# A change to a kernel

A Trainium2 kernel in raw Bass. Each change is traced through the code before it is run; then its result is given, and at the end why.

## The inputs

From the reference program:

~~~python
kernel_name = 'mk_hybrid_d2_jaxref_r8_4de81f'
~~~

The reference program's inputs, by name, type and shape:

~~~text
L0_attn_a_x: float32 [8, 256, 128]
L0_attn_a_W_r: float32 [128, 128]
L0_attn_a_b_r: float32 [128]
L0_attn_a_W_k: float32 [128, 128]
L0_attn_a_b_k: float32 [128]
L0_attn_a_W_v: float32 [128, 128]
L0_attn_a_b_v: float32 [128]
L0_attn_a_W_g: float32 [128, 128]
L0_attn_a_b_g: float32 [128]
L0_attn_a_W_o: float32 [128, 128]
L0_attn_a_b_o: float32 [128]
L0_attn_a_decay: float32 [16, 1, 1]
L0_attn_a_eta: float32 [16, 1, 1]
L0_attn_a_time_mix_r: float32 [1, 1, 128]
L0_attn_a_time_mix_k: float32 [1, 1, 128]
L0_attn_a_time_mix_v: float32 [1, 1, 128]
L0_attn_a_time_mix_g: float32 [1, 1, 128]
L0_attn_a_gn_weight: float32 [128]
L0_attn_a_gn_bias: float32 [128]
L0_attn_b_Wq: float32 [128, 512]
L0_attn_b_bq: float32 [512]
L0_attn_b_Wk: float32 [128, 128]
L0_attn_b_bk: float32 [128]
L0_attn_b_Wv: float32 [128, 512]
L0_attn_b_bv: float32 [512]
L0_attn_b_sink_scalars: float32 [64, 1, 1]
L0_attn_b_v_nulls: float32 [64, 8]
L0_attn_b_Wo: float32 [128, 128]
L0_attn_b_bo: float32 [128]
L0_ffn_Wqkv: float32 [6, 128, 3072]
L0_ffn_q_scale: float32 [6, 64]
L0_ffn_k_scale: float32 [6, 64]
L0_ffn_Wo: float32 [6, 1024, 128]
L0_ffn_ln_g: float32 [6, 128]
L0_ffn_ln_b: float32 [6, 128]
L0_ffn_W1: float32 [6, 128, 682]
L0_ffn_b1: float32 [6, 682]
L0_ffn_W2: float32 [6, 341, 128]
L0_ffn_b2: float32 [6, 128]
L1_attn_a_Wz: float32 [128, 128]
L1_attn_a_bz: float32 [128]
L1_attn_a_Wza: float32 [128, 128]
L1_attn_a_bza: float32 [128]
L1_attn_a_Wy: float32 [128, 128]
L1_attn_a_by: float32 [128]
L1_attn_a_Wya: float32 [128, 128]
L1_attn_a_bya: float32 [128]
L1_attn_a_norm_w: float32 [128]
L1_attn_a_lc_re: float32 [128]
L1_attn_a_lc_im: float32 [128]
L1_attn_b_wq: float32 [128, 128]
L1_attn_b_wk: float32 [128, 128]
L1_attn_b_wv: float32 [128, 128]
L1_attn_b_wo: float32 [128, 128]
L1_ffn_Wq: float32 [128, 128]
L1_ffn_Wk: float32 [128, 128]
L1_ffn_Wv: float32 [128, 128]
L1_ffn_Wo: float32 [128, 128]
L1_ffn_Wff: float32 [128, 128]
~~~

## The kernel

This version passes the check below. Parts that the changes do not touch are left out, as marked.

~~~python
from contextlib import ExitStack
import numpy as np
import concourse.bass as bass
from concourse import mybir
F32 = mybir.dt.float32
BF16 = mybir.dt.bfloat16
ALU = mybir.AluOpType
ACT = mybir.ActivationFunctionType
AX_X = mybir.AxisListType.X
ds = bass.ds
P = 128
B, T, C = 8, 256, 128
N = B * T
CH = 512
NCH = N // CH
DEPTH, FH, FD = 6, 16, 64
WIN = 32
INNER = FH * FD
PAIRS = FH // 2
DI = int(C * 4 * 2 / 3)
DIM = [min(P, DI - P * m) for m in range(-(-DI // P))]
UNITS_IN_BODY = 2
TILES = 2 * UNITS_IN_BODY
BODIES = B // UNITS_IN_BODY
NEG = -1.0e30
INPUTS = {}
def nth(turn, per_turn, j):
    return turn * per_turn + j + 1
def rotary_constants():
# ... lines 30 to 36 left out
    scale = base[None, :] ** power[:, None]
    scale = np.concatenate([scale, scale], -1)
# ... lines 39 to 49 left out
    first = m.copy()
# ... lines 51 to 83 left out
def program(nc, d, out, parts=ALL):
    ctx = ExitStack()
    with ctx:
# ... lines 87 to 95 left out
            def take(self, cols):
                got = arena[:, self.at:self.at + cols]
                self.at += cols
                assert self.at <= arena_cols, self.at
                return got
        XO = sb("XO", N)
        XN = sb("XN", N)
# ... lines 103 to 105 left out
        PS = ctx.enter_context(nc.psum_tensor("PS", [P, 8, CH], F32))
# ... lines 107 to 127 left out
        KT = [attn.take(PAIRS * (WIN + T)).rearrange("p (m t) -> p m t", m=PAIRS) for _ in range(UNITS_IN_BODY)]
        V = [attn.take(INNER) for _ in range(TILES)]
# ... lines 130 to 153 left out
        ln_scaled = sem("ln_scaled")
# ... lines 155 to 195 left out
        def wait_alone(eng, semaphore, count):
            if not isinstance(count, int):
                count = eng.compute_val(count)
            eng.wait_ge(phase_end, 0)
            eng.wait_ge(semaphore, count)
# ... lines 201 to 258 left out
        def ln_vector(dve, n, src, dst, gain=None):
# ... lines 260 to 262 left out
            def scale(c):
# ... lines 264 to 289 left out
        def fa_tensor(pe, call, n0):
# ... lines 291 to 326 left out
            def scores(g, tt, s):
                uu, par = divmod(tt, 2)
                if s == 0:
                    wait_alone(pe, turned_copied, nth(g, TURN_PER, place_qk(tt, 3)) + 2)
                    wait_alone(pe, mask_ready, nth(g, TILES, tt))
                for m in range(PAIRS):
                    for w in range(4):
                        at = par * P + w * WIN
                        last = pe.matmul(PS[w * WIN:(w + 1) * WIN, SCORE + s, m * FD:(m + 1) * FD],
                                         qT[s * FD:(s + 1) * FD, m, w * WIN:(w + 1) * WIN],
                                         KT[uu % 2][s * FD:(s + 1) * FD, m, at:at + 2 * WIN],
                                         start=False, stop=True, skip_group_check=True)
                last.then_inc(scores_ready, 1)
# ... lines 340 to 348 left out
            def heads(g, tt, half, final):
                par = tt % 2
                if half == 0:
                    pe.wait_ge(turned_copied, nth(g, TURN_PER, place_probs(tt, 1, final)) + 2)
                    pe.wait_ge(o_copied, nth(g, HEAD_PER, head_index(tt, 1)))
                    wait_alone(pe, vw_ready[par], nth(g, 2, tt // 2) * (16 * VW_COPIES[par]))
                for m in range(half * PAIRS // 2, (half + 1) * PAIRS // 2):
                    for w in range(4):
                        for s in range(2):
                            rows = slice(s * FD, (s + 1) * FD)
                            at = (m // 2) * P + w * WIN
                            last = pe.matmul(PS[(m % 2) * FD:(m % 2 + 1) * FD, HEAD + head_index(tt, s) % 2, at:at + WIN],
                                             VW[par][rows, w, m * FD:(m + 1) * FD], PT[rows, m, w * WIN:(w + 1) * WIN],
                                             start=True, stop=True)
                            if m == PAIRS - 1 and w == 3:
                                last.then_inc(o_ready, 1)
            def project(run, b, uu, half):
                g = run * BODIES + b
                n = 5 * uu + 4
                if half == 0:
                    if b == 0 and uu == 0:
                        pe.wait_ge(wo_loaded, (run + 1) * LOADS_WO)
                    pe.wait_ge(o_copied, nth(g, HEAD_PER, n))
                else:
                    pe.wait_ge(o_copied, nth(g, HEAD_PER, n - 1) + 2)
                for m in range(half * PAIRS // 2, (half + 1) * PAIRS // 2):
                    last = pe.matmul(PS[:, HEAD + n % 2, 0:T], Wo[:, m, :], AT[uu][:, m, :],
                                     start=(m == 0), stop=(m == PAIRS - 1))
                if half == 1:
                    last.then_inc(o_ready, 1)
# ... lines 379 to 630 left out
        def fa_scalar(act, call, n0):
# ... lines 632 to 662 left out
            def copy_turned(g, tt, c):
# ... lines 664 to 667 left out
                to = qT[:, m, :] if c < 2 else KT[uu % 2][:, m, WIN + par * P:WIN + (par + 1) * P]
                act.activation(to, PS[:, TURN + n % 2, :].rearrange("p (m t) -> p m t", m=4), ACT.Copy)\
                   .then_inc(turned_copied, 1)
            def exps(g, tt):
                act.wait_ge(scores_read, nth(g, TILES, tt) + 1)
                act.activation(E, sm, ACT.Exp).then_inc(exp_ready, 1)
            def write_mask(g, tt):
                S = PS[:, SCORE:SCORE + 2, :].rearrange("p s (m e) -> p (s m) e", e=FD)
# ... lines 676 to 691 left out
            def copy_projected(g, uu):
                n = 5 * uu + 4
                act.wait_ge(o_ready, nth(g, HEAD_PER, n))
                act.wait_ge(stream_added, nth(g, UNITS_IN_BODY, uu))
                act.activation(ysb, PS[:, HEAD + n % 2, 0:T], ACT.Copy).then_inc(o_copied, 1)
            M = len(DIM)
            def shift(g, b):
                at = (b - 1) % BODIES * CH
                act.wait_ge(stream_added, nth(g - 1, UNITS_IN_BODY, 1) + 1)
                act.activation(fx[0:64, :], XT[0:64, at:at + CH], ACT.Copy)
                act.activation(fx[64:128, :].rearrange("p (b t) -> p b t", t=T)[:, :, 1:T],
                               XT[64:128, at:at + CH].rearrange("p (b t) -> p b t", t=T)[:, :, 0:T - 1], ACT.Copy)\
                   .then_inc(shifted, 1)
# ... lines 705 to 712 left out
            def copy_gate(g, m, bank):
                act.wait_ge(up_ready, nth(g - 1, 2 * M, m))
                act.activation(gl[0:DIM[m], m, :], PS[0:DIM[m], QKV + bank, :], ACT.Identity,
                               bias=fvec[0:DIM[m], 3 + m:4 + m]).then_inc(gate_copied, 1)
# ... lines 717 to 800 left out
        def fa_vector(dve, call, n0):
            h3 = lambda a: a.rearrange("p (h e) -> p h e", e=FD)
            def softmax_shift(g, tt):
                S = PS[:, SCORE:SCORE + 2, :].rearrange("p s (m e) -> p (s m) e", e=FD)
# ... lines 805 to 809 left out
            def softmax_norm(g, tt, probs_turned):
# ... lines 811 to 816 left out
                rc = sst[:, 2, :].rearrange("p (s m o) -> p s m o", s=2, o=1).broadcast_to([P, 2, PAIRS, FD])
# ... lines 818 to 832 left out
            def add_stream(g, b, uu):
                at = slice((b * UNITS_IN_BODY + uu) * T, (b * UNITS_IN_BODY + uu + 1) * T)
# ... lines 835 to 848 left out
            def gated(g, m, bank):
                rows = slice(0, DIM[m])
# ... lines 851 to 854 left out
            def add_down(g, b, j, bank):
                at = (b - 1) % BODIES * CH + j * T
# ... lines 857 to 904 left out
        def fa_gpsimd(pool, call):
# ... lines 906 to 912 left out
            def rotate(g, tt, qk_turned):
                par = tt % 2
                for k in range(2):
                    part = slice(k * INNER, (k + 1) * INNER)
                    heads = lambda a: a[:, part].rearrange("p (h e) -> p h e", e=FD)
# ... lines 918 to 921 left out
                    halves = lambda a: a.rearrange("p h (s e) -> p h s e", s=2)
# ... lines 923 to 969 left out
        def ffn_sync(sp, call, K):
# ... lines 971 to 987 left out
            def windows(g, tt, first):
# ... lines 989 to 992 left out
                for w in range(4):
                    for half in range(2):
                        at = w + half - 1
                        if at < 0 and par == 0:
                            continue
                        fr = V[tt][at * WIN:(at + 1) * WIN, :] if at >= 0 else V[tt - 1][3 * WIN:4 * WIN, :]
                        for s in range(2):
                            rows = slice(s * FD + half * WIN, s * FD + (half + 1) * WIN)
# ... lines 1001 to 1210 left out
        def a0_scalar(act, n0):
# ... lines 1212 to 1218 left out
            for k in range(4):
                for c in range(NCH):
                    act.wait_ge(s_proj, k * NCH + c + 1)
                    bank = PS[:, (k % 2) * 4 + c, :]
                    to = chunk(a0_out[:, k * N:(k + 1) * N], c) if k < 3 else chunk(a0_G, c)
                    act.activation(to, bank, ACT.Sigmoid if k in (0, 3) else ACT.Identity,
                                   bias=a0_vec[:, 4 + k:5 + k]).then_inc(s_act, 1)
# ... lines 1226 to 1229 left out
            act.activation(a0_rn, a0_rn, ACT.Exp, bias=eps[:, 1:2], scale=-0.5).then_inc(s_rn, 1)
            act.wait_ge(s_unit, 5)
            with act.Fori(0, T // STEPS) as turn:
                for q in range(STEPS):
# ... lines 1234 to 1240 left out
                    act.activation(a0_small[:, 1:2], a0_small[:, 0:1], ACT.Ln, bias=eps[:, 3:4],
                                   scale=1.0 / MAX_NORM2).then_inc(scan_norm, 1)
# ... lines 1243 to 1245 left out
                    act.activation(a0_F[:, ds(g + 1, 1)], a0_small[:, 2:3], ACT.Exp, scale=-0.5).then_inc(scan_norm, 1)
            act.wait_ge(s_stat, 9)
            act.activation(a0_small[:, 42:43], a0_small[:, 41:42], ACT.Ln, bias=eps[:, 0:1]).then_inc(s_rn, 1)
            act.wait_ge(s_rn, 3)
            act.activation(a0_small[:, 43:44], a0_small[:, 42:43], ACT.Exp, scale=-0.5).then_inc(s_rn, 1)
        def a0_tensor(pe, n0):
            ln_tensor(pe, n0, XO)
            for k in range(4):
                pe.wait_ge(s_mix, k + 1)
                for c in range(NCH):
                    if k >= 2:
                        pe.wait_ge(s_act, (k - 2) * NCH + c + 1)
                    if k == 0 and c == 0:
                        pe.wait_ge(ln_scaled, (n0 + 1) * NCH)
# ... lines 1260 to 1298 left out
        def a1_tensor(pe, n0):
            ln_tensor(pe, n0, XO)
            pe.wait_ge(a1_loaded, 16 * 6)
            pe.wait_ge(ln_scaled, (n0 + 1) * NCH)
            for k in range(3):
                for c in range(NCH):
                    if k == 2:
                        pe.wait_ge(a1_gate, c + 1)
                    pe.matmul(PS[:, (k % 2) * 4 + c, :], a1_w[k], chunk(XN, c), start=True, stop=True)\
# ... lines 1308 to 1314 left out
        def a1_scalar(act, n0):
            ln_scalar(act, n0)
            for k, of in ((0, 0), (1, 2)):
                for c in range(NCH):
# ... lines 1319 to 1321 left out
                    act.activation(chunk(a1_S, c), PS[:, c, :], ACT.Sigmoid, bias=a1_vec[:, of:of + 1])\
                       .then_inc(a1_sigmoid, 1)
            log_exp_tables(act)
            for c in range(NCH):
# ... lines 1326 to 1329 left out
                act.activation(chunk(a1_S, c), PS[:, 4 + c, :], ACT.Ln, bias=eps[:, 2:3]).then_inc(a1_log, 1)
                act.wait_ge(a1_log, c + 1)
                act.activation(chunk(a1_S, c), chunk(a1_S, c), ACT.Exp, scale=-0.5).then_inc(a1_rms, 1)
        def a1_vector(dve, n0):
            ln_vector(dve, n0, XO, XN)
# ... lines 1335 to 1352 left out
            for k in range(2):
                table_of = lambda j: a1_tab[:, j:j + 1, :].broadcast_to([P, B, T])
# ... lines 1355 to 1362 left out
            cross = a1_cross.rearrange("p (o t) -> p o t", o=1).broadcast_to([P, CH // T, T])
# ... lines 1364 to 1379 left out
                dve.wait_ge(a1_y, c + 1)
                dve.tensor_tensor(chunk(XO, c), chunk(XO, c), chunk(a1_GY, c), ALU.add)
        SMALL = 16
        GROUPS, HEADS_IN_GROUP, GROUP = 4, 4, 32
        PAIRS8 = SMALL // 2
        hd = Space(0)
        hd_w = [hd.take(C) for _ in range(5)]
        hd_only = hd.take(HEADS_IN_GROUP)
        hd_x = hd.take(T)
        hd_q = hd.take(T)
        hd_k = hd.take(T)
        hd_m = [hd.take(T) for _ in range(HEADS_IN_GROUP)]
# ... lines 1392 to 1399 stand in the diff
        hd_y = hd.take(N)
        hd_loaded = sem("hd_loaded")
        hd_zeroed = sem("hd_zeroed")
        hd_entered = sem("hd_entered")
        hd_proj = sem("hd_proj")
        hd_projected = sem("hd_projected")
        hd_masked = sem("hd_masked")
        hd_scores = sem("hd_scores")
        hd_max = sem("hd_max")
        hd_bias = sem("hd_bias")
        hd_exp = sem("hd_exp")
        hd_recip = sem("hd_recip")
        hd_v_ready = sem("hd_v_ready")
        hd_out = sem("hd_out")
        hd_copied = sem("hd_copied")
        tail_lin = sem("tail_lin")
        tail_sq = sem("tail_sq")
        tail_sum = sem("tail_sum")
        tail_floor = sem("tail_floor")
        tail_log = sem("tail_log")
        tail_rn = sem("tail_rn")
        tail_z = sem("tail_z")
        tail_gelu = sem("tail_gelu")
        MIX_SCALE = float(1.0 / np.sqrt(np.float32(C)))
        def head_of(u, s):
            return 2 * (u % 2) + s, u // 2
        def mix_sync(sp):
# ... lines 1427 to 1478 stand in the diff
                    if k == 0 and c == 0:
                        pe.wait_ge(hd_copied, (run + 1) * B + 1)
                    if k == 1:
                        pe.wait_ge(tail_z, nth(n - 1, NCH, c))
                    pe.matmul(PS[:, c, :], hd_w[3 + k], chunk(hd_Z, c), start=True, stop=True).then_inc(tail_lin, 1)
# ... lines 1484 to 1528 stand in the diff
                    act.wait_ge(tail_lin, nth(n, NCH, c))
                    act.activation(chunk(hd_sq, c), PS[:, c, :], ACT.Square).then_inc(tail_sq, 1)
                for c in range(NCH):
                    act.wait_ge(tail_floor, nth(n, NCH, c))
                    act.activation(chunk(hd_rn, c), chunk(hd_rn, c), ACT.Ln, scale=float(C * 2 ** 24)).then_inc(tail_log, 1)
                    act.wait_ge(tail_log, nth(n, NCH, c))
                    act.activation(chunk(hd_rn, c), chunk(hd_rn, c), ACT.Exp, bias=eps[:, 1:2], scale=-0.5)\
                       .then_inc(tail_rn, 1)
# ... lines 1537 to 1586 stand in the diff
                    dve.wait_ge(tail_sum, nth(n, NCH, c))
                    dve.tensor_scalar(chunk(hd_rn, c), PS[:, 4 + c, :], 1e-24 / C, None, ALU.max).then_inc(tail_floor, 1)
                for c in range(NCH):
                    dve.wait_ge(tail_rn, nth(n, NCH, c))
                    dve.tensor_tensor(chunk(hd_Z, c), PS[:, c, :], chunk(hd_rn, c), ALU.mult).then_inc(tail_z, 1)
# ... lines 1592 to 1597 stand in the diff
        BLOCKS = 3 * P
        b1_s = [b1.take(2 * BLOCKS).rearrange("p (h j) -> p h j", h=2) for _ in range(2)]
        b1_e = [b1.take(2 * BLOCKS).rearrange("p (h j) -> p h j", h=2) for _ in range(2)]
        b1_t = [b1.take(2 * BLOCKS).rearrange("p (h j) -> p h j", h=2) for _ in range(2)]
        b1_added = sem("b1_added")
        b1_max = sem("b1_max")
        b1_sum = sem("b1_sum")
        b1_probs = sem("b1_probs")
        b1_turned = sem("b1_turned")
        b1_copied = sem("b1_copied")
        b1_lin = sem("b1_lin")
        B1_SCALE = float(1.0 / np.sqrt(8.0))
        ROW_BLOCKS = ((0, P), (P, BLOCKS))
        def b1_sync(sp):
            for k, name in enumerate(("wq", "wk", "wv", "wo")):
                sp.dma_start(hd_w[k], d[f"b1_{name}"]).then_inc(hd_loaded, 16)
            sp.dma_start(hd_only, d["c_only"]).then_inc(hd_loaded, 16)
            sp.dma_start(b1_mask, d["c_causal"]).then_inc(hd_loaded, 16)
        def b1_tensor(pe, run, n0):
            ln_tensor(pe, n0, XO)
            wait_alone(pe, hd_loaded, 16 * 6 * (run + 1))
            def project(g):
                pe.wait_ge(hd_entered, g + 1)
                for k in range(2):
                    last = pe.matmul(PS[:, 7, k * T:(k + 1) * T], hd_w[k], hd_x, start=True, stop=True)
                last.then_inc(hd_proj, 1)
            def batch(g, b, final):
                def scores(u):
                    if u >= 2:
                        wait_alone(pe, b1_added, nth(b, 2 * PAIRS8, 2 * (u - 2) + 1))
                    for q, lo, hi in ((0, 0, P), (P, P, BLOCKS)):
                        for s in range(2):
                            grp, v = head_of(u, s)
                            rows = slice(grp * GROUP, (grp + 1) * GROUP)
                            last = pe.matmul(PS[:, (u % 2) * 2 + s, lo:hi], hd_m[v][rows, q:q + P], b1_ks[rows, lo:hi],
                                             start=True, stop=True)
                    last.then_inc(hd_scores, 1)
                def turn(u):
# ... lines 1636 to 1638 left out
                    for s in range(2):
                        for k, at in enumerate((0, 2, 1)):
                            last = pe.transpose(PS[:, 4 + s, at * P:(at + 1) * P],
                                                b1_e[u % 2][:, s, k * P:(k + 1) * P], ident[:])
                    last.then_inc(b1_turned, 1)
                def heads(u):
                    pe.wait_ge(b1_copied, nth(b, PAIRS8, u))
                    if u == 0:
                        pe.wait_ge(hd_v_ready, (g + 1) * PAIRS8)
                    for t, q, lo, hi in ((0, 0, 0, T), (1, P, T, BLOCKS)):
                        for s in range(2):
                            grp, v = head_of(u, s)
                            rows = slice(grp * GROUP, (grp + 1) * GROUP)
                            at = grp * VGROUP + v * GROUP
                            last = pe.matmul(PS[rows, 6, q:T], hd_vm[:, t, at:at + GROUP], b1_t[u % 2][:, s, lo:hi],
                                             start=(v == 0 and t == 0), stop=(v == HEADS_IN_GROUP - 1 and t == 1),
                                             skip_group_check=True)
                    last.then_inc(hd_out, 1)
                wait_alone(pe, hd_masked, (g + 1) * HEADS_IN_GROUP)
                wait_alone(pe, hd_projected, g * 3 + 2)
                for t in range(2):
                    last = pe.matmul(PS[:, 7, t * C:(t + 1) * C], hd_x[:, t * P:(t + 1) * P], hd_w[2], start=True, stop=True)
                last.then_inc(hd_proj, 1)
                scores(0)
                scores(1)
                for u in range(PAIRS8):
                    if u + 2 < PAIRS8:
                        scores(u + 2)
                    turn(u)
                    if u > 0:
                        heads(u - 1)
                    if u == PAIRS8 - 3 and not final:
                        project(g + 1)
                heads(PAIRS8 - 1)
            project(run * B + 1)
            with pe.Fori(0, B - 1) as b:
                batch(run * B + b + 1, b, False)
            batch(run * B + B, B - 1, True)
            pe.wait_ge(hd_copied, (run + 1) * B + 1)
            for c in range(NCH):
                pe.matmul(PS[:, c, :], hd_w[3], chunk(hd_Z, c), start=True, stop=True).then_inc(b1_lin, 1)
        def b1_scalar(act, run, n0):
            ln_scalar(act, n0)
            wait_alone(act, ln_scaled, (n0 + 1) * NCH)
            def enter(g, b):
                act.wait_ge(hd_proj, g * 2)
                act.activation(hd_x, XN[:, ds(b * T, T)], ACT.Copy).then_inc(hd_entered, 1)
            def copy_projected(g):
                act.wait_ge(hd_proj, g * 2 + 1)
                act.wait_ge(hd_scores, g * PAIRS8)
                act.activation(b1_ks[:, 0:T], PS[:, 7, T:2 * T], ACT.Copy)
                act.activation(b1_ks[:, T:T + P], PS[:, 7, T:T + P], ACT.Copy).then_inc(hd_projected, 1)
                act.wait_ge(hd_masked, g * HEADS_IN_GROUP)
                act.activation(hd_q, PS[:, 7, 0:T], ACT.Copy).then_inc(hd_projected, 1)
            def batch(g, b, final):
                act.wait_ge(hd_proj, g * 2 + 2)
                act.wait_ge(hd_v_ready, g * PAIRS8)
                act.activation(hd_v, PS[:, 7, 0:2 * C].rearrange("p (t n) -> p t n", t=2), ACT.Copy)\
                   .then_inc(hd_projected, 1)
                if not final:
                    enter(g + 1, b + 1)
                def copy(u):
                    act.wait_ge(b1_turned, nth(b, PAIRS8, u))
                    if u >= 2:
                        act.wait_ge(hd_out, nth(g, PAIRS8, u - 2))
                    act.activation(b1_t[u % 2], PS[:, 4:6, 0:BLOCKS], ACT.Copy).then_inc(b1_copied, 1)
                for u in range(PAIRS8):
                    act.wait_ge(hd_bias, nth(g, PAIRS8, u))
                    if u >= 2:
                        act.wait_ge(b1_turned, nth(b, PAIRS8, u - 2))
                    for s in range(2):
                        for t, (lo, hi) in enumerate(ROW_BLOCKS):
                            st = hd_st[u % 2]
                            last = act.activation(b1_e[u % 2][:, s, lo:hi], b1_s[u % 2][:, s, lo:hi], ACT.Exp,
                                                  bias=st[:, 4 + 2 * t + s:5 + 2 * t + s], scale=B1_SCALE,
                                                  accum_out=st[:, 8 + 2 * t + s:9 + 2 * t + s])
                    last.then_inc(hd_exp, 1)
# ... lines 1716 to 1720 left out
                act.wait_ge(hd_out, (g + 1) * PAIRS8)
                act.activation(hd_Z[:, ds(b * T, T)], PS[:, 6, 0:T], ACT.Copy).then_inc(hd_copied, 1)
# ... lines 1723 to 1727 left out
        def b1_vector(dve, run, n0):
            ln_vector(dve, n0, XO, XN)
            dve.memset(hd_vm, 0.0).then_inc(hd_zeroed, 1)
            wait_alone(dve, hd_loaded, 16 * 6 * (run + 1))
            wait_alone(dve, hd_zeroed, run + 1)
            def mask(g):
                dve.wait_ge(hd_projected, g * 3 + 2)
                dve.wait_ge(hd_scores, g * PAIRS8)
                for v in range(HEADS_IN_GROUP):
                    dve.tensor_scalar(hd_m[v], hd_q, hd_only[:, v:v + 1], None, ALU.mult).then_inc(hd_masked, 1)
            def batch(g, b, final):
                dve.wait_ge(hd_projected, g * 3 + 3)
                dve.wait_ge(hd_out, g * PAIRS8)
                for t in range(2):
                    to = hd_vm[:, t, :].rearrange("p (h x) -> p h x", x=40)[:, :, 0:8]
                    last = dve.tensor_copy(to, hd_v[:, t, :].rearrange("p (h x) -> p h x", x=8))
                last.then_inc(hd_v_ready, PAIRS8)
                def shift(u):
                    st, S = hd_st[u % 2], b1_s[u % 2]
                    dve.wait_ge(hd_scores, nth(g, PAIRS8, u))
                    if u >= 2:
                        dve.wait_ge(hd_exp, nth(g, PAIRS8, u - 2))
                    banks = PS[:, (u % 2) * 2:(u % 2) * 2 + 2, :]
                    mask = b1_mask.rearrange("p (o j) -> p o j", o=1).broadcast_to([P, 2, 2 * P])
                    dve.tensor_copy(S[:, :, 2 * P:BLOCKS], banks[:, :, 2 * P:BLOCKS]).then_inc(b1_added, 1)
                    dve.tensor_tensor(S[:, :, 0:2 * P], banks[:, :, 0:2 * P], mask, ALU.add).then_inc(b1_added, 1)
                    dve.wait_ge(b1_added, nth(b, 2 * PAIRS8, 2 * u + 1))
                    for t, (lo, hi) in enumerate(ROW_BLOCKS):
                        dve.tensor_reduce(st[:, 2 * t:2 * t + 2], S[:, :, lo:hi], AX_X, ALU.max)\
                           .then_inc(hd_max if t else b1_max, 1)
                    dve.wait_ge(b1_max, nth(b, PAIRS8, u))
                    dve.wait_ge(hd_max, nth(g, PAIRS8, u))
                    dve.tensor_scalar(st[:, 4:8], st[:, 0:4], -B1_SCALE, None, ALU.mult).then_inc(hd_bias, 1)
                def normalise(u):
                    st, e = hd_st[u % 2], b1_e[u % 2]
# ... lines 1763 to 1786 left out
        BR, BH = 4, 16
        UNITS = BH
        PAIRS_B0 = UNITS // 2
        STAGES = UNITS // 4
# ... lines 1791 to 1868 left out
        def b0_tensor(pe, n0):
# ... lines 1870 to 1889 left out
            def scores(b, par, i):
                p, k = divmod(i, 3)
                n = p // 2
                rows_of = lambda s: slice((2 * (p % 2) + s) * 32, (2 * (p % 2) + s + 1) * 32)
                if i % CHUNKS == 0:
                    wait_alone(pe, b0_entered, nth(b, 2, 2 * (i // CHUNKS) + 1))
                if i % 6 == 0:
                    wait_alone(pe, b0_km, nth(b, STAGES, n))
                wait_alone(pe, b0_soft, nth(b, CHUNKS, i - 3) + 3)
                kt, qt = BLOCK_KEYS[k]
                for s in range(2):
                    last = pe.matmul(PS[:, 2 * k + s, :], b0_KM[n % 2][rows_of(s), kt * P:(kt + 1) * P],
                                     b0_qb[(par + i // CHUNKS) % 2][rows_of(s), :, qt * P:(qt + 1) * P],
                                     start=True, stop=True)
                last.then_inc(b0_scores, 1)
            def heads(b, par, p):
                pe.wait_ge(b0_evac, nth(b, PAIRS_B0, p - 1) + 1)
                for u in (2 * p, 2 * p + 1):
                    h0 = head_of_unit(u) * BR
                    half = (u % 2) * T
                    pe.wait_ge(b0_masked, nth(b, UNITS, u))
                    w = b0_w[:, u % 8, :].rearrange("p (k r j) -> p k r j", k=3, r=BR)
                    value = lambda kt, r: b0_vb[par][:, kt * VROW + (h0 + r) * 9:kt * VROW + (h0 + r) * 9 + 32]
                    for r in range(BR):
                        pe.matmul(PS[r * 32:(r + 1) * 32, 6, half:half + T], value(0, r), w[:, 0:3:2, r, :],
                                  start=True, stop=False, skip_group_check=True)
                    for r in range(BR):
                        last = pe.matmul(PS[r * 32:(r + 1) * 32, 6, half + P:half + T], value(1, r), w[:, 1, r, :],
                                         start=False, stop=True, skip_group_check=True)
                last.then_inc(b0_out, 1)
# ... lines 1920 to 1991 left out
        def b0_vector(dve, n0):
# ... lines 1993 to 2000 left out
            for c in range(NCH):
                for j in range(PAIRS_QK):
                    n = ITEMS * c + 2 * j
                    to = chunk(b0_Q[:, j, :], c) if j < BR else chunk(b0_K, c)
# ... lines 2005 to 2034 left out
            def masked_keys(b, n):
                at = (b + n // STAGES) * T
# ... lines 2037 to 2051 left out
            def context(b, p):
# ... lines 2053 to 2057 left out
                X = b0_ctx.rearrange("p (s q r e) -> p s q r e", s=2, q=2, e=8)
# ... lines 2059 to 2071 left out
                for q in range(2):
                    to = CT5[:, ds(b * 2 + q, 1), g2:g2 + 2, v, :].rearrange("p o s e -> p (o s) e")
# ... lines 2074 to 2127 left out
        K, n0, run, plan, calls = 1, 0, 0, [], {"ffn": 0, "mix": 0}
        for part in parts:
# ... lines 2130 to 2137 left out
        def _(sp):
# ... lines 2139 to 2155 left out
        def _(pe):
            load_tensor(pe)
            meet(pe, 1)
            for part, K, n0, call, run in plan:
# ... lines 2160 to 2168 left out
                if part == "mix":
# ... lines 2170 to 2175 left out
        def _(act):
            act.sem_inc(qkv_copied, 2)
            act.sem_inc(turned_copied, 2)
            act.sem_inc(o_copied, 2)
            act.sem_inc(b0_out, 4)
            act.sem_inc(scan_norm, 4)
            for semaphore, of_batch in ((hd_entered, 1), (hd_proj, 2), (hd_projected, 3), (hd_scores, PAIRS8),
                                        (hd_exp, PAIRS8), (hd_out, PAIRS8), (hd_copied, 1)):
                act.sem_inc(semaphore, of_batch)
            load_scalar(act)
            meet(act, 1)
            for part, K, n0, call, run in plan:
# ... lines 2188 to 2196 left out
                if part == "mix":
# ... lines 2198 to 2203 left out
        def _(dve):
            dve.sem_inc(scores_read, 1)
            dve.sem_inc(b0_soft, 3)
            dve.sem_inc(b0_evac, 1)
            dve.sem_inc(b0_turned, 2)
            dve.sem_inc(b0_done, 1)
            dve.sem_inc(t1_ready, 3)
            dve.sem_inc(t2_ready, 3)
            dve.sem_inc(norm2_own, 1)
            for semaphore, of_batch in ((hd_masked, HEADS_IN_GROUP), (hd_max, PAIRS8), (hd_bias, PAIRS8),
                                        (hd_recip, PAIRS8), (hd_v_ready, PAIRS8)):
                dve.sem_inc(semaphore, of_batch)
            dve.sem_inc(stream_added, 1)
            dve.sem_inc(down_added, 8)
            meet(dve, 1)
            for part, K, n0, call, run in plan:
# ... lines 2220 to 2227 left out
                    a1_vector(dve, n0)
                if part == "mix":
                    mix_vector(dve, run, call, n0)
                if part == "attn_b1":
                    b1_vector(dve, run, n0)
                meet(dve, K + 1)
        @block.gpsimd
        def _(pool):
            meet(pool, 1)
            for part, K, n0, call, run in plan:
                if part == "ffn":
                    ffn_gpsimd(pool, call, K, n0)
# ... lines 2240 to 2245 stand in the diff
    d = {k: a[k] for k in ("L0_attn_a_x", "L0_ffn_Wqkv", "L0_ffn_Wo", "L0_ffn_W1", "L0_ffn_W2")}
    b1 = a["L0_ffn_b1"]
    vectors = np.zeros((DEPTH, P, 9), np.float32)
    vectors[:, :, 0] = a["L0_ffn_ln_g"]
    vectors[:, :, 1] = a["L0_ffn_ln_b"]
    vectors[:, :, 2] = a["L0_ffn_b2"]
    for m, rows in enumerate(DIM):
        vectors[:, :rows, 3 + m] = b1[:, DI + P * m:DI + P * m + rows]
        vectors[:, :rows, 6 + m] = b1[:, P * m:P * m + rows]
    d["ffn_vectors"] = vectors
    q, k = a["L0_ffn_q_scale"], a["L0_ffn_k_scale"]
    d["ffn_scales"] = np.concatenate([q, k, np.roll(q, FD // 2, 1), np.roll(k, FD // 2, 1)], 1)
# ... lines 2258 to 2260 left out
    for k, name in enumerate("rkvg"):
        v[:, k] = a[f"L0_attn_a_time_mix_{name}"].reshape(C)
# ... lines 2263 to 2276 left out
    order = np.arange(C).reshape(16, 4, 2).transpose(0, 2, 1).reshape(-1)
    swapped = order.reshape(16, 2, 4)[:, ::-1].reshape(-1)
    Wq, bq = a["L0_attn_b_Wq"].reshape(C, 4, C), a["L0_attn_b_bq"].reshape(4, C)
    d["b0_Wq"] = np.stack([Wq[:, :, order], Wq[:, :, swapped]], 2).reshape(C, 8 * C)
# ... lines 2281 to 2283 left out
    v[:, 0:8] = np.stack([bq[:, order], bq[:, swapped]], 1).reshape(8, C).T
    v[:, 8], v[:, 9], v[:, 10] = bk[order], bk[swapped], a["L0_attn_b_bo"]
    d["b0_vectors"] = v
    by_head = lambda m: m.reshape(-1, 4, 16, 8).transpose(0, 2, 1, 3).reshape(-1, 4 * C)
# ... lines 2288 to 2292 left out
def kernel(**inputs):
# ... lines 2294 to 2299 left out
    out = nc.dram_tensor("out_x", (B, T, C), F32, kind="ExternalOutput").ap()
    program(nc, d, out)
    return run_bass_kernel_spmd(nc, [arrays], core_ids=[0]).results[0]["out_x"]
~~~

## The check

Each version is built for the chip and then run in the instruction-level simulator with its race detector on. The run must end, and the outputs must be finite and agree with the reference within bounds. A version can fail by a data race, a semaphore race, a deadlock, NaN or inf, wrong values, a read of memory that it has not written, or a refusal by the build. The simulator fills memory that was never written with NaN and refuses most reads of bytes that still belong to an earlier tile.

## Change 1, to the kernel above

~~~diff
--- before.py
+++ after.py
@@ -1392,8 +1392,13 @@
         hd_v = hd.take(2 * C).rearrange("p (t n) -> p t n", t=2)
         VGROUP = HEADS_IN_GROUP * 40
         hd_vm = hd.take(2 * GROUPS * VGROUP).rearrange("p (t n) -> p t n", t=2)
-        hd_e = [hd.take(4 * T).rearrange("p (h t q) -> p h t q", h=2, t=2) for _ in range(2)]
         hd_st = [hd.take(16) for _ in range(2)]
+        RING = 3
+        mx_e = [hd.take(4 * T).rearrange("p (h t q) -> p h t q", h=2, t=2) for _ in range(RING)]
+        mx_st = [hd.take(16) for _ in range(RING)]
+        mx_q = [hd.take(T) for _ in range(2)]
+        mx_m = [[hd.take(T) for _ in range(HEADS_IN_GROUP)] for _ in range(2)]
+        mx_v = [hd.take(2 * C).rearrange("p (t n) -> p t n", t=2) for _ in range(2)]
         hd_Z = hd.take(N)
         hd_sq = hd.take(N)
         hd_rn = hd.take(N)
@@ -1427,52 +1432,70 @@
             for k, name in enumerate(("Wq", "Wk", "Wv", "Wo", "Wff")):
                 sp.dma_start(hd_w[k], d[f"L1_ffn_{name}"]).then_inc(hd_loaded, 16)
             sp.dma_start(hd_only, d["c_only"]).then_inc(hd_loaded, 16)
-        def project_tensor(pe, g):
-            pe.wait_ge(hd_entered, g + 1)
-            for k in range(2):
-                last = pe.matmul(PS[:, 5, k * T:(k + 1) * T], hd_w[k], hd_x, start=True, stop=True)
-            last.then_inc(hd_proj, 1)
-            for t in range(2):
-                last = pe.matmul(PS[:, 6, t * C:(t + 1) * C], hd_x[:, t * P:(t + 1) * P], hd_w[2], start=True, stop=True)
-            last.then_inc(hd_proj, 1)
+        UNITS_MIX = B * PAIRS8
+        MIX_OUT, MIX_PROJ = 6, 7
+        def score_banks(u):
+            return PS[:, 2 * (u % RING):2 * (u % RING) + 2, :].rearrange("p h (t q) -> p h t q", t=2)
         def mix_tensor(pe, run, call, n0):
             ln_tensor(pe, n0, XO)
             wait_alone(pe, hd_loaded, 16 * 6 * (run + 1))
-            def batch(g, final):
-                def scores(u):
-                    if u >= 2:
-                        wait_alone(pe, hd_exp, nth(g, PAIRS8, u - 2))
-                    for t in range(2):
-                        for s in range(2):
-                            grp, v = head_of(u, s)
-                            rows = slice(grp * GROUP, (grp + 1) * GROUP)
-                            last = pe.matmul(PS[:, (u % 2) * 2 + s, t * T:(t + 1) * T],
-                                             hd_m[v][rows, t * P:(t + 1) * P], hd_q[rows, :], start=True, stop=True)
-                    last.then_inc(hd_scores, 1)
-                def heads(u):
-                    pe.wait_ge(hd_v_ready, nth(g, PAIRS8, u))
-                    for t in range(2):
-                        for s in range(2):
-                            grp, v = head_of(u, s)
-                            at = grp * VGROUP + v * GROUP
-                            last = pe.matmul(PS[grp * GROUP:(grp + 1) * GROUP, 4, 0:T], hd_vm[:, t, at:at + GROUP],
-                                             hd_e[u % 2][:, s, t, :], start=(v == 0 and t == 0),
-                                             stop=(v == HEADS_IN_GROUP - 1 and t == 1), skip_group_check=True)
-                    last.then_inc(hd_out, 1)
-                wait_alone(pe, hd_masked, (g + 1) * HEADS_IN_GROUP)
-                wait_alone(pe, hd_projected, (g + 1) * 3)
-                scores(0)
-                scores(1)
-                for u in range(PAIRS8):
-                    if u + 2 < PAIRS8:
-                        scores(u + 2)
-                    heads(u)
-                    if u == PAIRS8 - 3 and not final:
-                        project_tensor(pe, g + 1)
-            project_tensor(pe, run * B + 1)
-            with pe.Fori(0, B - 1) as b:
-                batch(run * B + b + 1, False)
-            batch(run * B + B, True)
+            first = (run * B + 1) * PAIRS8
+            def project(b):
+                g = run * B + 1 + b
+                pe.wait_ge(hd_projected, g * 3)
+                x = XN[:, b * T:(b + 1) * T]
+                for k in range(2):
+                    last = pe.matmul(PS[:, MIX_PROJ, k * T:(k + 1) * T], hd_w[k], x, start=True, stop=True)
+                last.then_inc(hd_proj, 1)
+            def project_values(b):
+                g = run * B + 1 + b
+                pe.wait_ge(hd_projected, g * 3 + 2)
+                for t in range(2):
+                    x = XN[:, b * T + t * P:b * T + (t + 1) * P]
+                    last = pe.matmul(PS[:, MIX_PROJ, t * C:(t + 1) * C], x, hd_w[2], start=True, stop=True)
+                last.then_inc(hd_proj, 1)
+            def scores(u):
+                b, n = divmod(u, PAIRS8)
+                g = run * B + 1 + b
+                if n == 0:
+                    pe.wait_ge(hd_masked, (g + 1) * HEADS_IN_GROUP)
+                    pe.wait_ge(hd_projected, g * 3 + 2)
+                if u >= RING:
+                    pe.wait_ge(hd_exp, first + u - RING + 1)
+                for t in range(2):
+                    for s in range(2):
+                        grp, v = head_of(n, s)
+                        rows = slice(grp * GROUP, (grp + 1) * GROUP)
+                        last = pe.matmul(score_banks(u)[:, s, t, :], mx_m[b % 2][v][rows, t * P:(t + 1) * P],
+                                         mx_q[b % 2][rows, :], start=True, stop=True)
+                last.then_inc(hd_scores, 1)
+            def heads(u):
+                b, n = divmod(u, PAIRS8)
+                if n == 0:
+                    pe.wait_ge(hd_copied, run * B + 1 + b)
+                pe.wait_ge(hd_v_ready, first + u + 1)
+                for t in range(2):
+                    for s in range(2):
+                        grp, v = head_of(n, s)
+                        at = grp * VGROUP + v * GROUP
+                        last = pe.matmul(PS[grp * GROUP:(grp + 1) * GROUP, MIX_OUT, 0:T], hd_vm[:, t, at:at + GROUP],
+                                         mx_e[u % RING][:, s, t, :], start=(v == 0 and t == 0),
+                                         stop=(v == HEADS_IN_GROUP - 1 and t == 1), skip_group_check=True)
+                last.then_inc(hd_out, 1)
+            pe.wait_ge(ln_scaled, (n0 + 1) * NCH)
+            project(0)
+            project_values(0)
+            scores(0)
+            scores(1)
+            for u in range(UNITS_MIX):
+                b, n = divmod(u, PAIRS8)
+                if n == 2 and b + 1 < B:
+                    project(b + 1)
+                if n == 4 and b + 1 < B:
+                    project_values(b + 1)
+                if u + 2 < UNITS_MIX:
+                    scores(u + 2)
+                heads(u)
             for k in range(2):
                 n = 2 * call + k
                 for c in range(NCH):
@@ -1484,45 +1507,49 @@
                 for c in range(NCH):
                     pe.wait_ge(tail_sq, nth(n, NCH, c))
                     pe.matmul(PS[:, 4 + c, :], mean_w[:], chunk(hd_sq, c), start=True, stop=True).then_inc(tail_sum, 1)
-        def project_scalar(act, g, b):
-            act.wait_ge(hd_proj, g * 2)
-            act.activation(hd_x, XN[:, ds(b * T, T)], ACT.Copy).then_inc(hd_entered, 1)
         def mix_scalar(act, run, call, n0):
             ln_scalar(act, n0)
-            wait_alone(act, ln_scaled, (n0 + 1) * NCH)
-            def copy_projected(g):
+            act.sem_inc(hd_entered, B)
+            first = (run * B + 1) * PAIRS8
+            def copy_keys(b):
+                g = run * B + 1 + b
                 act.wait_ge(hd_proj, g * 2 + 1)
-                act.wait_ge(hd_scores, g * PAIRS8)
-                act.activation(hd_q, PS[:, 5, 0:T], ACT.Copy).then_inc(hd_projected, 1)
                 act.wait_ge(hd_masked, g * HEADS_IN_GROUP)
-                act.activation(hd_k, PS[:, 5, T:2 * T], ACT.Copy).then_inc(hd_projected, 1)
+                act.activation(hd_k, PS[:, MIX_PROJ, T:2 * T], ACT.Copy).then_inc(hd_projected, 1)
+                act.wait_ge(hd_scores, (g - 1) * PAIRS8)
+                act.activation(mx_q[b % 2], PS[:, MIX_PROJ, 0:T], ACT.Identity, scale=MIX_SCALE).then_inc(hd_projected, 1)
+            def copy_values(b):
+                g = run * B + 1 + b
                 act.wait_ge(hd_proj, g * 2 + 2)
-                act.wait_ge(hd_v_ready, g * PAIRS8)
-                act.activation(hd_v, PS[:, 6, 0:2 * C].rearrange("p (t n) -> p t n", t=2), ACT.Copy)\
+                act.wait_ge(hd_v_ready, (g - 1) * PAIRS8)
+                act.activation(mx_v[b % 2], PS[:, MIX_PROJ, 0:2 * C].rearrange("p (t n) -> p t n", t=2), ACT.Copy)\
                    .then_inc(hd_projected, 1)
-            def batch(g, b, final):
-                if not final:
-                    project_scalar(act, g + 1, b + 1)
-                for u in range(PAIRS8):
-                    act.wait_ge(hd_bias, nth(g, PAIRS8, u))
-                    if u >= 2:
-                        act.wait_ge(hd_out, nth(g, PAIRS8, u - 2))
-                    for s in range(2):
-                        for t in range(2):
-                            st = hd_st[u % 2]
-                            last = act.activation(hd_e[u % 2][:, s, t, :], PS[:, (u % 2) * 2 + s, t * T:(t + 1) * T],
-                                                  ACT.Exp, bias=st[:, 4 + 2 * s + t:5 + 2 * s + t], scale=MIX_SCALE,
-                                                  accum_out=st[:, 8 + 2 * s + t:9 + 2 * s + t])
-                    last.then_inc(hd_exp, 1)
-                if not final:
-                    copy_projected(g + 1)
-                act.wait_ge(hd_out, (g + 1) * PAIRS8)
-                act.activation(hd_Z[:, ds(b * T, T)], PS[:, 4, 0:T], ACT.Copy).then_inc(hd_copied, 1)
-            project_scalar(act, run * B + 1, 0)
-            copy_projected(run * B + 1)
-            with act.Fori(0, B - 1) as b:
-                batch(run * B + b + 1, b, False)
-            batch(run * B + B, B - 1, True)
+            def copy_out(b):
+                act.wait_ge(hd_out, first + (b + 1) * PAIRS8)
+                act.activation(hd_Z[:, b * T:(b + 1) * T], PS[:, MIX_OUT, 0:T], ACT.Copy).then_inc(hd_copied, 1)
+            def exps(u):
+                st = mx_st[u % RING]
+                act.wait_ge(hd_bias, first + u + 1)
+                if u >= RING:
+                    act.wait_ge(hd_out, first + u - RING + 1)
+                for s in range(2):
+                    for t in range(2):
+                        k = 2 * s + t
+                        last = act.activation(mx_e[u % RING][:, s, t, :], score_banks(u)[:, s, t, :], ACT.Exp,
+                                              bias=st[:, k:k + 1], scale=1.0, accum_out=st[:, 4 + k:5 + k])
+                last.then_inc(hd_exp, 1)
+            copy_keys(0)
+            copy_values(0)
+            for u in range(UNITS_MIX):
+                b, n = divmod(u, PAIRS8)
+                exps(u)
+                if n == 0 and b > 0:
+                    copy_out(b - 1)
+                if n == 3 and b + 1 < B:
+                    copy_keys(b + 1)
+                if n == 5 and b + 1 < B:
+                    copy_values(b + 1)
+            copy_out(B - 1)
             for k in range(2):
                 n = 2 * call + k
                 for c in range(NCH):
@@ -1537,50 +1564,36 @@
             for c in range(NCH):
                 act.wait_ge(tail_z, nth(2 * call + 1, NCH, c))
                 act.activation(chunk(hd_y, c), chunk(hd_Z, c), ACT.Gelu).then_inc(tail_gelu, 1)
-        def mask_vector(dve, g, source, which):
-            dve.wait_ge(hd_projected, g * 3 + which)
-            dve.wait_ge(hd_scores, g * PAIRS8)
-            for v in range(HEADS_IN_GROUP):
-                dve.tensor_scalar(hd_m[v], source, hd_only[:, v:v + 1], None, ALU.mult).then_inc(hd_masked, 1)
         def mix_vector(dve, run, call, n0):
             ln_vector(dve, n0, XO, XN)
             dve.memset(hd_vm, 0.0).then_inc(hd_zeroed, 1)
-            wait_alone(dve, hd_loaded, 16 * 6 * (run + 1))
+            dve.sem_inc(hd_max, UNITS_MIX)
             wait_alone(dve, hd_zeroed, run + 1)
-            def batch(g, final):
-                def shift(u):
-                    st = hd_st[u % 2]
-                    dve.wait_ge(hd_scores, nth(g, PAIRS8, u))
-                    dve.tensor_reduce(st[:, 0:4], PS[:, (u % 2) * 2:(u % 2) * 2 + 2, :]
-                                      .rearrange("p h (t q) -> p (h t) q", t=2), AX_X, ALU.max).then_inc(hd_max, 1)
-                    dve.wait_ge(hd_max, nth(g, PAIRS8, u))
-                    dve.tensor_scalar(st[:, 4:8], st[:, 0:4], -MIX_SCALE, None, ALU.mult).then_inc(hd_bias, 1)
-                def values(u):
-                    st = hd_st[u % 2]
-                    grp, v = head_of(u, 0)
-                    dve.wait_ge(hd_exp, nth(g, PAIRS8, u))
-                    dve.reciprocal(st[:, 12:16], st[:, 8:12]).then_inc(hd_recip, 1)
-                    dve.wait_ge(hd_recip, nth(g, PAIRS8, u))
-                    if u == 0:
-                        dve.wait_ge(hd_projected, (g + 1) * 3)
-                    dve.wait_ge(hd_out, g * PAIRS8)
-                    to = hd_vm[:, :, grp * VGROUP:(grp + 2) * VGROUP].rearrange("p t (h x) -> p t h x", h=2)\
-                        [:, :, :, v * 40:v * 40 + 8]
-                    fr = hd_v[:, :, grp * GROUP:(grp + 2) * GROUP].rearrange("p t (h x) -> p t h x", h=2)\
-                        [:, :, :, v * 8:v * 8 + 8]
-                    rc = st[:, 12:16].rearrange("p (h t o) -> p t h o", h=2, o=1).broadcast_to([P, 2, 2, 8])
-                    dve.tensor_tensor(to, fr, rc, ALU.mult).then_inc(hd_v_ready, 1)
-                shift(0)
-                for u in range(PAIRS8):
-                    if u + 1 < PAIRS8:
-                        shift(u + 1)
-                    values(u)
-                if not final:
-                    mask_vector(dve, g + 1, hd_k, 2)
-            mask_vector(dve, run * B + 1, hd_k, 2)
-            with dve.Fori(0, B - 1) as b:
-                batch(run * B + b + 1, False)
-            batch(run * B + B, True)
+            first = (run * B + 1) * PAIRS8
+            def shift(u):
+                dve.wait_ge(hd_scores, first + u + 1)
+                dve.tensor_reduce(mx_st[u % RING][:, 0:4], PS[:, 2 * (u % RING):2 * (u % RING) + 2, :]
+                                  .rearrange("p h (t q) -> p (h t) q", t=2), AX_X, ALU.max, negate=True).then_inc(hd_bias, 1)
+            def values(u):
+                b, n = divmod(u, PAIRS8)
+                grp, v = head_of(n, 0)
+                st = mx_st[u % RING]
+                dve.wait_ge(hd_exp, first + u + 1)
+                dve.reciprocal(st[:, 8:12], st[:, 4:8]).then_inc(hd_recip, 1)
+                if n == 0:
+                    dve.wait_ge(hd_projected, (run * B + 2 + b) * 3)
+                dve.wait_ge(hd_out, first + u - PAIRS8 + 1)
+                dve.wait_ge(hd_recip, first + u + 1)
+                to = hd_vm[:, :, grp * VGROUP:(grp + 2) * VGROUP].rearrange("p t (h x) -> p t h x", h=2)                    [:, :, :, v * 40:v * 40 + 8]
+                fr = mx_v[b % 2][:, :, grp * GROUP:(grp + 2) * GROUP].rearrange("p t (h x) -> p t h x", h=2)                    [:, :, :, v * 8:v * 8 + 8]
+                rc = st[:, 8:12].rearrange("p (h t o) -> p t h o", h=2, o=1).broadcast_to([P, 2, 2, 8])
+                dve.tensor_tensor(to, fr, rc, ALU.mult).then_inc(hd_v_ready, 1)
+            shift(0)
+            shift(1)
+            for u in range(UNITS_MIX):
+                if u + 2 < UNITS_MIX:
+                    shift(u + 2)
+                values(u)
             for k in range(2):
                 n = 2 * call + k
                 for c in range(NCH):
@@ -1592,6 +1605,15 @@
             for c in range(NCH):
                 dve.wait_ge(tail_gelu, nth(call, NCH, c))
                 dve.tensor_tensor(chunk(XO, c), chunk(XO, c), chunk(hd_y, c), ALU.add)
+        def mix_gpsimd(pool, run):
+            wait_alone(pool, hd_loaded, 16 * 6 * (run + 1))
+            for b in range(B):
+                g = run * B + 1 + b
+                pool.wait_ge(hd_projected, g * 3 + 1)
+                pool.wait_ge(hd_scores, (g - 1) * PAIRS8)
+                for v in range(HEADS_IN_GROUP):
+                    only = hd_only[:, v:v + 1].broadcast_to([P, T])
+                    pool.tensor_tensor(mx_m[b % 2][v], hd_k, only, ALU.mult).then_inc(hd_masked, 1)
         b1 = Space(hd.at)
         b1_ks = b1.take(3 * P)
         b1_mask = b1.take(2 * P)
@@ -2240,6 +2262,8 @@
                     K += 1
                 if part == "attn_b0":
                     b0_gpsimd(pool)
+                if part == "mix":
+                    mix_gpsimd(pool, run)
                 meet(pool, K + 1)
 def laid_out(inputs):
     a = {k: np.asarray(v) for k, v in inputs.items()}
~~~

### Trace

1. Hunks in order.
- Allocation: `hd_e` goes; new are `mx_e` (3×1024 columns), `mx_st` (3×16), `mx_q` (2×256), `mx_m` (2×4×256), `mx_v` (2×256).
- `mix_tensor`: unrolled over u = 0..63; scores in banks 0..5 by `u % 3`, output in bank 6, projections in bank 7, read straight from `XN`.
- `mix_scalar`: `sem_inc(hd_entered, B)`; key, query, value and output copies; exps with a ring of 3; `st` columns 0:4 bias, 4:8 sums.
- `mix_vector`: `sem_inc(hd_max, UNITS_MIX)`; `shift` becomes one negated reduce; `mask_vector` and the `hd_loaded` wait go.
- `mix_gpsimd`: new, writes `mx_m` from `hd_k` and `hd_only`; called in the gpsimd block.

2. Counts. Let g0 = run·B+1 and `first` = 8·g0. From the start-up increments, each batch semaphore stands at g0 × its per-batch count on entry. One mix run adds: `hd_proj` 16, `hd_projected` 24, `hd_masked` 32, `hd_scores`, `hd_bias`, `hd_exp`, `hd_recip`, `hd_v_ready`, `hd_out` 64 each, `hd_copied` 8; `hd_entered` 8 and `hd_max` 64 by `sem_inc`. All equal B × per-batch, so `attn_b1` finds its totals. Nothing in mix waits on `hd_entered` or `hd_max`, and `meet` stands between parts.

3. Space. Growth is 3072+48+512+2048+512−2048 = 4144 columns. `arena_cols` is left out, so the total cannot be compared with it.

4. Bank 7, relative counts. `project(0)` waits `hd_projected` 3g0 (met), `hd_proj` +1. `copy_keys` waits it, copies k (3g+1), then q (3g+2). `project_values` waits 3g+2, so both reads finish first; `hd_proj` 2g+2; `copy_values` gives 3g+3 = 3(g+1), the wait of the next `project`. The bank passes hand to hand. The two increments at 3g+1 and 3g+2 come from one engine whose queue the Trainium skill, PSUM page, calls strict FIFO.

5. Gpsimd. `pool.wait_ge(hd_projected, g*3+1)` orders the read of `hd_k`; the next `hd_k` write waits `hd_masked` 4(g+1). `mx_m[b%2]` and `mx_q[b%2]` were last read by the scores of batch b−2, finished at `hd_scores` = 8(g−1), the wait on both writers. Operands are SBUF only, the four outputs are disjoint, and `hd_only` is covered by `wait_alone(pool, hd_loaded, …)`. `scores(u)` at n = 0 waits 4(g+1) masks and 3g+2. `mx_v[b%2]` is rewritten after `hd_v_ready` 8(g−1) and read after `hd_projected` 3(g+1). These hold.

6. Deadlock? PE order: scores 0, 1, 2, heads 0, scores 3, heads 1, project(1), scores 4, heads 2. `heads(0)` needs `values(0)`, which follows `shift(2)` (scores 2, issued earlier) and `exps(0)`. `project_values(1)` at u = 4 needs `copy_keys(1)`, which follows `exps(3)`; that needs `shift(3)` and `heads(0)`, both reachable from earlier PE work. `scores(8)` at u = 6 needs masks of batch 1, available after `copy_keys(1)`. `heads(8)` waits `hd_copied` g0+1 from `copy_out(0)`, after `exps(8)`, which needs `shift(8)` and `heads(5)`; `copy_out(0)` needs `heads(7)`. `shift(10)` precedes `values(8)` and needs `scores(10)`, issued before `heads(8)` and waiting on `exps(7)`. Last trips: `shift(63)` at u = 61, `copy_out(7)` brings `hd_copied` to (run+1)·8+1, the tail's wait. No cycle appears.

7. Score banks and `mx_e`. `scores(u)` waits `exps(u−3)`, which itself waited `shift(u−3)`; `exps(u)` waits `hd_bias` first+u+1, so ACT and DVE never share a bank. `mx_e[u%3]` is rewritten after `heads(u−3)`; `heads(u)` reads it after `values(u)`, which waited `exps(u)`. The tail's writes into banks 0..3 follow `copy_out(7)` on ACT, behind `exps(63)`.

8. Bank 6 accumulation. n = 0, t = 0 starts quadrants 0 and 1, n = 1 quadrants 2 and 3; each `start` clears only its own quadrant. `heads` at n = 0 waits for the previous `copy_out`. No flag is lost.

9. `mx_st` ring, writer `shift(u+3)` on columns 0:4 against the bias read of `exps(u)`: `shift(u+3)` waits `scores(u+3)`, which waited `exps(u)`. Closed. `exps(u+3)` overwrites 4:8, read by the reciprocal of `values(u)`; it waits `heads(u)`, which waited `hd_v_ready` of `values(u)`, which waited `hd_recip`. Closed. The reciprocal of u+3 overwrites 8:12, read by the multiply of `values(u)`; it waits `exps(u+3)`, same chain. Closed. `hd_exp` rides on the last of four activations only; the first three are covered by ACT's FIFO queue.

10. `hd_vm`. `values(u)` writes columns v·40..v·40+8 in groups grp, grp+1, waiting `hd_out` first+u−7, that is `heads(u−8)`. The old wait was for the whole previous batch, `g * PAIRS8`. Does another head read these columns? `heads` reads `at = grp*160 + v*32`, 32 wide: v=0 0:32, v=1 32:64, v=2 64:96, v=3 96:128. Writes: 0:8, 40:48, 80:88, 120:128. Each write lies in its own v's window only. With n → (grp pair 2(n%2), v = n//2), the sole earlier reader is `heads(u−8)`. For u = 8 the wait is first+1, `heads(0)`; for u = 63, first+56, `heads(55)`; for u = 0, first−7, already met, with the previous part behind `meet`. The narrower wait suffices. The memset is ordered by `wait_alone(dve, hd_zeroed, run+1)`.

11. `XN` on PE. `pe.wait_ge(ln_scaled, (n0+1)*NCH)` replaces the ACT wait and precedes `project(0)`. `XN` serves as moving operand in `a1_tensor`; as stationary operand `x` it is [128,128] with static slices. Its dtype comes from `sb`, left out.

12. Values. q is scaled by `MIX_SCALE` at the copy; scores are k-masked · scaled q, the max is negated, and `Exp` uses scale 1.0 and bias −max: the same exp(scale·(s − max)), the scale being positive. Bias index k = 2s+t matches `(h t)`; `rc` keeps its layout, shifted to 8:12. Bank 7 holds q at 0:T and k at T:2T as bank 5 did. `Identity` is called without a bias; `negate=True` on `tensor_reduce` is new and the Trainium skill does not say how either is built.

13. Semaphore ordering. Several waits ask for values long passed (`(g−1)*8`, first+u−7); every semaphore has one incrementing engine within mix. `hd_masked` now comes from gpsimd and is awaited only at multiples of 4; the Trainium skill, GPSIMD page, warns that cores run ahead between instructions, but a full count of four covers all four masks, and batch b+1's masks cannot start before `copy_keys(b+1)` has seen 4(g+1).

14. Weighing. No certain fault was found. Open risks, by order met: a build refusal (arena growth, `negate`, bias-less `Identity`), then a race report on a ring. The riskiest new access is the `hd_vm` write of `values(u)` against PE's reads, closed by `dve.wait_ge(hd_out, first + u - PAIRS8 + 1)`. The forecast is a pass.

Verdict before the run: it passes the check (chance of passing: 66 in 100).

### Result

The version passed the check. It also gave the right result on a Trainium2 chip.

## Why change 1 passed

A near version failed with a data race:

~~~text
PsumBankConflict: PSUM bank conflict (core 0): PE WRITE(PS) and the earlier DVE READ(PS) both use PSUM bank 0, partitions 0-31, and nothing orders them: the earlier instruction is DVE instruction #4803 and engine PE is only synchronized with DVE instructions through #4801.
Prior Instruction I-31462 : DVE TensorReduce wait:S[hd_scores]>=9 out=[dt.float32@arena_set+7076:[[44400, 128], [1, 4]]] in=[dt.float32@PS_set:[[4096, 128], [768, 4], [1, 256]]] op=AluOpType.max axis=AxisListType.X negate=True  update:S[hd_bias]++1
[cut]
~~~

From that version to this one (the hunks that bear on the fault; 3 others are left out):

~~~diff
--- before.py
+++ after.py
@@ -1435,7 +1435,6 @@
         UNITS_MIX = B * PAIRS8
         MIX_OUT, MIX_PROJ = 6, 7
-        def score_slot(u):
-            halves = PS[:, 0:6, :].rearrange("p b (h q) -> p (b h) q", h=2)
-            return halves[:, u % RING:2 * 6:RING, :]
+        def score_banks(u):
+            return PS[:, 2 * (u % RING):2 * (u % RING) + 2, :].rearrange("p h (t q) -> p h t q", t=2)
         def mix_tensor(pe, run, call, n0):
             ln_tensor(pe, n0, XO)
@@ -1465,22 +1463,23 @@
                 if u >= RING:
                     pe.wait_ge(hd_exp, first + u - RING + 1)
-                if u >= 1:
-                    wait_alone(pe, hd_scores, first + u)
-                for grp in range(GROUPS):
-                    rows = slice(grp * GROUP, (grp + 1) * GROUP)
-                    last = pe.matmul(score_slot(u)[:, grp, :], mx_m[b % 2][v][rows, t * P:(t + 1) * P], mx_q[b % 2][rows, :],
-                                     start=True, stop=True)
+                for t in range(2):
+                    for s in range(2):
+                        grp, v = head_of(n, s)
+                        rows = slice(grp * GROUP, (grp + 1) * GROUP)
+                        last = pe.matmul(score_banks(u)[:, s, t, :], mx_m[b % 2][v][rows, t * P:(t + 1) * P],
+                                         mx_q[b % 2][rows, :], start=True, stop=True)
                 last.then_inc(hd_scores, 1)
             def heads(u):
                 b, n = divmod(u, PAIRS8)
-                v, t = divmod(n, 2)
                 if n == 0:
                     pe.wait_ge(hd_copied, run * B + 1 + b)
                 pe.wait_ge(hd_v_ready, first + u + 1)
-                for grp in range(GROUPS):
-                    at = grp * VGROUP + v * GROUP
-                    last = pe.matmul(PS[grp * GROUP:(grp + 1) * GROUP, MIX_OUT, 0:T], hd_vm[:, t, at:at + GROUP],
-                                     mx_e[u % RING][:, grp, :], start=(n == 0), stop=(n == PAIRS8 - 1),
-                                     skip_group_check=True)
+                for t in range(2):
+                    for s in range(2):
+                        grp, v = head_of(n, s)
+                        at = grp * VGROUP + v * GROUP
+                        last = pe.matmul(PS[grp * GROUP:(grp + 1) * GROUP, MIX_OUT, 0:T], hd_vm[:, t, at:at + GROUP],
+                                         mx_e[u % RING][:, s, t, :], start=(v == 0 and t == 0),
+                                         stop=(v == HEADS_IN_GROUP - 1 and t == 1), skip_group_check=True)
                 last.then_inc(hd_out, 1)
             pe.wait_ge(ln_scaled, (n0 + 1) * NCH)
@@ -1534,7 +1533,9 @@
                 if u >= RING:
                     act.wait_ge(hd_out, first + u - RING + 1)
-                for grp in range(GROUPS):
-                    last = act.activation(mx_e[u % RING][:, grp, :], score_slot(u)[:, grp, :], ACT.Exp,
-                                          bias=st[:, grp:grp + 1], scale=1.0, accum_out=st[:, 4 + grp:5 + grp])
+                for s in range(2):
+                    for t in range(2):
+                        k = 2 * s + t
+                        last = act.activation(mx_e[u % RING][:, s, t, :], score_banks(u)[:, s, t, :], ACT.Exp,
+                                              bias=st[:, k:k + 1], scale=1.0, accum_out=st[:, 4 + k:5 + k])
                 last.then_inc(hd_exp, 1)
             copy_keys(0)
@@ -1572,8 +1573,9 @@
             def shift(u):
                 dve.wait_ge(hd_scores, first + u + 1)
-                dve.tensor_reduce(mx_st[u % RING][:, 0:4], score_slot(u), AX_X, ALU.max, negate=True).then_inc(hd_bias, 1)
+                dve.tensor_reduce(mx_st[u % RING][:, 0:4], PS[:, 2 * (u % RING):2 * (u % RING) + 2, :]
+                                  .rearrange("p h (t q) -> p (h t) q", t=2), AX_X, ALU.max, negate=True).then_inc(hd_bias, 1)
             def values(u):
                 b, n = divmod(u, PAIRS8)
-                v, t = divmod(n, 2)
+                grp, v = head_of(n, 0)
                 st = mx_st[u % RING]
                 dve.wait_ge(hd_exp, first + u + 1)
~~~

The weak place is the ring of three score slots in PSUM, shared by PE, DVE and ACT. `score_banks(u)` gives each slot two whole banks: 0-1, 2-3, 4-5. Consecutive units never meet in a bank, and reuse is guarded by `pe.wait_ge(hd_exp, first + u - RING + 1)`: `exps(u-3)` waited on `hd_bias`, so the reduce of `shift(u-3)` is finished too.

The near version cut banks 0..5 into twelve halves and took `halves[:, u % RING:2 * 6:RING, :]`. Slot 0 is halves 0, 3, 6, 9 (banks 0, 1, 3, 4); slot 1 is halves 1, 4, 7, 10 (banks 0, 2, 3, 5). The message's read, `[768, 4], [1, 256]` behind `hd_scores>=9`, is `shift(0)` on slot 0. The PE write is cut from the message; it is likely `scores(1)`, whose first matmul writes half 1 in bank 0. Its only wait in the printed lines, `wait_alone(pe, hd_scores, first + u)`, is met by the same increment that releases `shift(0)`, and the `hd_exp` wait starts at u = 3.

The columns are disjoint, but the rule is per bank and quadrant. The message applies it, and the Trainium skill, "PSUM — Partial Sum Buffer", states that two engines on one bank and quadrant collide even at different addresses, with an error and wrong reads. The near version on a chip: not run.

The trace in hindsight. Step 7 decided it, with step 1's assignment of banks 0..5 by `u % 3`: it closed slot reuse through `hd_exp` and `hd_bias`, but left unsaid that PE's write of the next slot is safe because each slot owns whole banks. Step 14 named the `hd_vm` write as riskiest; the near version failed on the score banks instead. Step 3 rested on the left-out `arena_cols`, step 11 on the left-out `sb`, and step 12 left `negate=True` and the bias-less `Identity` open. The pass and the chip run settle all four: the arena fits, the operands build, the values agree.

To carry over. When a ring of PSUM slots is laid out anew, list the banks each slot touches and check that slots in use at the same time by different engines share none; disjoint columns inside one bank and quadrant are not enough.
